# A change to a kernel

A Trainium2 kernel in raw Bass for eight cores. Each change is traced through the code before it is run; then its result is given, and at the end why.

## The inputs

From the reference program:

~~~python
kernel_name = 'mk_macaron_d1_jaxref_2048_f2dcb5'
~~~

The reference program's inputs, by name, type and shape, before any split over the cores:

~~~text
L0_attn_x: float32 [16, 2048, 2048]
L0_attn_q_kernel: float32 [2048, 2048]
L0_attn_k_kernel: float32 [2048, 512]
L0_attn_v_kernel: float32 [2048, 512]
L0_attn_out_kernel: float32 [2048, 2048]
L0_ffn_in_gamma: float32 [2048]
L0_ffn_in_beta: float32 [2048]
L0_ffn_agg_w: float32 [2048, 2048]
L0_ffn_agg_b: float32 [2048]
L0_ffn_pn_gamma: float32 [2048]
L0_ffn_pn_beta: float32 [2048]
L0_ffn_d1_w: float32 [2048, 8192]
L0_ffn_d1_b: float32 [8192]
L0_ffn_d2_w: float32 [8192, 2048]
L0_ffn_d2_b: float32 [2048]
L0_ffn_bc_w: float32 [2048, 2048]
L0_ffn_bc_b: float32 [2048]
L0_ffn_gate_w: float32 [2048, 2048]
L0_ffn_gate_b: float32 [2048]
L0_ffn_out_gamma: float32 [2048]
L0_ffn_out_beta: float32 [2048]
~~~

## The kernel

This version passes the check below. Parts that the changes do not touch are left out, as marked.

~~~python
import math
from contextlib import ExitStack
import numpy as np
import concourse.bass as bass
import concourse.mybir as mybir
from concourse.bass_utils import run_bass_kernel_spmd
F32 = mybir.dt.float32
BF16 = mybir.dt.bfloat16
AF = mybir.ActivationFunctionType
ALU = mybir.AluOpType
AX = mybir.AxisListType.X
TWO_PI = 2.0 * math.pi
TWO_PI_A = 6.28125
TWO_PI_B = float(np.float32(TWO_PI - TWO_PI_A))
TWO_PI_C = float(np.float32(TWO_PI - TWO_PI_A - TWO_PI_B))
PI_LO = float(np.nextafter(np.float32(math.pi), np.float32(0)))
ROUND = 12582912.0
INV_FREQ = (np.float32(1.0) / np.power(np.float32(10000.0), np.arange(0, 128, 2, dtype=np.float32)
                                       / np.float32(128))).astype(np.float32)
S, T, D, HF, HD, NH, NKV, KSTEPS = 2, 2048, 2048, 8192, 128, 16, 4, 4
G = NH // NKV
KT = D // 128
TT = T // 128
NT = S * TT
KVW = NKV * HD
EXP_SHIFT = 16.0
NB = NT // 4
NU = NB * NH
NJ = NU * 8
# ... lines 30 to 36 stand in the diff
RING = (6, 4)
GATE_FROM = 12
GATE_LAST = 112
KEPT = range(18, 32)
PART = len(KEPT) // 2
def block(L):
    if L < 8:
        return "agg", 0, L
    if L >= NBLK - 8:
        return "bc", 0, L - (NBLK - 8)
    ks, i = divmod(L - 8, 64)
    return ("d1", ks, i) if i < 32 else ("d2", ks, i - 32)
def cast_block(f, L):
    return f == 0 and L >= NBLK - 8
def kept(f, L):
    stage, ks, i = block(L)
    return KEPT.index(i) if f == 0 and stage == "d2" and ks and i in KEPT else None
def chain_steps():
    idle = [("idle",)] * 2
    def norm(key, turn):
        yield ("stats", key)
        yield from idle
        yield ("mean", key)
        yield ("dev", key)
        yield ("norm", key)
        if turn is not None:
            yield from idle
            yield ("turn", turn)
            yield ("copy", turn)
            yield from idle
    yield from norm("x", None)
    yield from norm("in", 0)
    for L in range(NBLK):
# ... lines 70 to 107 left out
    out, before = {}, {}
# ... lines 109 to 144 left out
def thought_uses():
    for f in range(2):
        turned = "TA"[f]
        for step in STEPS[f]:
            if step[0] == "lout":
                yield ("acc", f, "last"), "A", "v"
            elif step[0] == "mean":
                yield ("ls", f, step[1]), "A", "v"
            elif step[0] == "turn":
                yield ("tr", f, step[1]), turned, "v"
            elif step[0] == "turnh":
                yield ("h", f, step[1], step[2]), turned, "v"
            elif step[0] == "block":
# ... lines 158 to 160 left out
                elif stage != "d1" and i == 0:
# ... lines 162 to 165 left out
    filled, emptied, before, last, n = {}, {}, {}, {}, {"v": 0, "a": 0}
# ... lines 167 to 170 left out
        before[key] = last.get(bank)
# ... lines 172 to 174 left out
def gate_chunks():
    out, q, total = [], 0, NT * 4
    for L in range(NBLK):
        if L < GATE_FROM:
            upto = 0
        elif L < FIRST:
# ... lines 181 to 206 left out
def acc_done(J):
    u, j = divmod(J, 8)
    return u * 8 + max(j, 1)
def build_nc():
# ... lines 211 to 218 left out
    for name, shape in [
        ("qk", [D, NH * HD]), ("kk", [D, KVW]), ("vk", [D, KVW]), ("ok", [NH * HD, D]),
# ... lines 221 to 233 left out
    vd = dint("vd", [S, NKV, 128, TT, HD], BF16)
    sgd = dint("sgd", [S, T, D], BF16)
    gwv, qkv_, kkv, vkv, okv = (w[k].rearrange("(a p) n -> p a n", p=128)
                                for k in ("gw", "qk", "kk", "vk", "ok"))
    def rows_of(t, n):
        return t[n // TT, (n % TT) * 128:(n % TT) * 128 + 128, :]
# ... lines 240 to 249 left out
    with ExitStack() as st:
# ... lines 251 to 289 left out
        wbig = sb("wbig", [128, KT, D], BF16)
# ... lines 291 to 327 left out
        with ExitStack() as sc:
# ... lines 329 to 331 left out
            cosT = sb2("cosT", [128, TT, 64])
            sinT = sb2("sinT", [128, TT, 64])
            wkv = sb2("wkv", [128, KT, 2 * KVW], BF16)
# ... lines 335 to 341 left out
            vq = sb2("vq", [128, NKV, 4, HD], BF16)
# ... lines 343 to 347 left out
            with ExitStack() as sc2:
                def sb2t(n, s, d=F32):
                    return sc2.enter_context(nc.sbuf_tensor(n, s, d))
                ang, rnd, red, pos = (sb2t(n, [128, TT, 64])[:, :, :] for n in ("ang", "rnd", "red", "pos"))
            qk = sb2("qkb", [128, 2, D + KVW], BF16)
# ... lines 353 to 355 left out
        with ExitStack() as sc:
# ... lines 357 to 361 left out
            with ExitStack() as sc2:
                kr = sc2.enter_context(nc.sbuf_tensor("kr", [128, 2, T], BF16))
                vr = sc2.enter_context(nc.sbuf_tensor("vr", [128, 2, TT, HD], BF16))
# ... lines 365 to 388 left out
        d_wb = sem("d_wb")
# ... lines 390 to 392 left out
        d_gw = [sem(f"d_gw{i}") for i in range(4)]
# ... lines 394 to 426 left out
        d_wkv = sem("d_wkv")
# ... lines 428 to 432 left out
        d_vs = sem("d_vs")
# ... lines 434 to 445 left out
        a_pj = sem("a_pj")
# ... lines 447 to 502 left out
        def home(f, L):
# ... lines 504 to 507 left out
            if i < 8:
                return wbig[:, 2 * i:2 * i + 2, :]
# ... lines 510 to 524 left out
        def to_block(chain):
            while True:
                step = next(chain)
                if step[0] == "block":
                    stage, ks, i = block(step[1])
                    if stage == "d1" and i % 8 == 7:
                        next(chain)
                    return
        def tile_at(n):
            s, qb = BLOCKS[n // 4]
            return s * TT + qb * 4 + TILES[n % 4]
# ... lines 536 to 543 left out
        def prog_sync():
# ... lines 545 to 555 left out
            def thought(f):
# ... lines 557 to 584 left out
                def load_last_kv(g):
                    s, kv = divmod(g, NKV)
# ... lines 587 to 589 left out
                    e.dma_start(t["win"][:, g % 3, 1, :], vd[s, kv].rearrange("p i d -> p (i d)")).then_inc(
# ... lines 591 to 594 left out
                else:
                    for s in range(S):
                        e.dma_start(t["win"][:, 3, s, :], qd[s * TT + TT - 1].rearrange(
# ... lines 598 to 600 left out
                for step in STEPS[f]:
# ... lines 602 to 604 left out
                    elif step[0] == "lred":
# ... lines 606 to 608 left out
                    elif step == ("copy", 0):
                        e.wait_ge(v_tn, f * 6 + 1)
                        load_norm(f, ("png", "pnb"))
                    elif step[0] == "block":
# ... lines 613 to 615 left out
                            store(step[1] + 2)
                        for L in LOADS_AT[f][step[1]]:
                            load(L)
                    yield step
            def store_sig(n):
                e.wait_ge(v_sg, n + 1)
                e.dma_start(rows_of(sgd, n), sg[:, n % 2, :]).then_inc(d_sg[n % 2], 16)
            def ffn1():
                e.wait_ge(g_zero, 2)
                load_last(0, x_in)
                load_norm(0, ("ing", "inb"))
                chain = thought(0)
                for L in range(NBLK):
                    to_block(chain)
                    for q in GATE[L]:
                        n, c = divmod(q, 4)
                        if c == 1 and n:
                            store_sig(n - 1)
                        if q == NT * 4 - 1:
                            store_sig(NT - 1)
                for i in range(2):
                    e.wait_ge(d_sg[i], 16 * (NT // 2))
            def proj():
                def load(n):
                    sl = n % 3
                    if n >= 3:
                        e.wait_ge(a_l1, n - 2)
                        e.wait_ge(d_x1[sl], 16 * (n // 3))
                    e.dma_start(x2t[:, sl, :], rows_of(x_in, n)).then_inc(d_xa[sl], 16)
                    if n >= 2:
                        e.wait_ge(v_x1, n - 1)
                    e.dma_start(sg2[:, n % 2, :], rows_of(sgd, n)).then_inc(d_sl[n % 2], 16)
                def store_x1(n):
                    e.wait_ge(v_x1, n + 1)
                    e.dma_start(rows_of(xs1, n), x2t[:, n % 3, :]).then_inc(d_x1[n % 3], 16)
                def store_qkv(m):
                    s, it = divmod(m, TT)
                    e.wait_ge(a_tr, TURNED["q1", m][1])
                    e.dma_start(qd[m], qT[:, :, :]).then_inc(d_qs, 16)
                    if m % 4 == 3:
                        e.wait_ge(a_tr, TURNED["k", m][1])
                        e.dma_start(kd[s, :, :, (it - 3) * 128:(it + 1) * 128].rearrange(
                            "k d t -> d k t"), kq[:, :, :]).then_inc(d_ks, 16)
                        e.wait_ge(a_pj, 6 * m + 6)
                        e.dma_start(vd[s, :, :, it - 3:it + 1, :].rearrange("k p i d -> p k (i d)"),
                                    vq[:, :, :, :].rearrange("p k i d -> p k (i d)")).then_inc(d_vs, 16)
                load(0)
                load(1)
                store_x1(0)
                load(2)
                store_x1(1)
                for n in range(NT + 1):
                    if n + 3 < NT:
                        load(n + 3)
                    if n + 2 < NT:
                        store_x1(n + 2)
                    if n:
                        store_qkv(n - 1)
                e.wait_ge(d_qs, 16 * NT)
                e.wait_ge(d_ks, 16 * (NT // 4))
                e.wait_ge(d_vs, 16 * (NT // 4))
                for i in range(3):
                    e.wait_ge(d_x1[i], 16 * len(range(i, NT, 3)))
            def attend():
                def load_group(g):
                    b, kv = divmod(g, NKV)
                    s, qb = BLOCKS[b]
                    n0 = s * TT + qb * 4
                    sl = g % 2
                    if g >= 2:
                        e.wait_ge(p_s, (g - 1) * 64)
                    e.dma_start(kr[:, sl, :], kd[s, kv]).then_inc(d_k[sl], 16)
                    e.dma_start(qr[:, sl, :, :, :].rearrange("d n h t -> d n (h t)"),
                                qd[n0:n0 + 4, :, kv * 4:kv * 4 + 4, :].rearrange(
                                    "n d h t -> d n (h t)")).then_inc(d_q[sl], 16)
                    if g >= 2:
                        e.wait_ge(p_pv, (g - 1) * 32)
                    e.dma_start(vr[:, sl, :, :], vd[s, kv]).then_inc(d_v[sl], 16)
                def load_x(n):
                    if n >= 2:
                        e.wait_ge(d_xo[n % 2], 16 * (n // 2))
                    e.dma_start(xa[:, n % 2, :], rows_of(xs1, tile_at(n))).then_inc(d_xr[n % 2], 16)
                def store_x(n):
                    e.wait_ge(v_op, 4 * n + 4)
                    e.dma_start(rows_of(xs2, tile_at(n)), xa[:, n % 2, :]).then_inc(d_xo[n % 2], 16)
                def load_piece(q):
                    c, t = divmod(q, 4)
                    if q == 8:
                        e.wait_ge(p_s, 2 * NJ)
                        e.wait_ge(p_pv, NJ)
                    elif q < 8 and q % 4 == 0:
                        e.wait_ge(d_xo[q // 4], 16 * ((NT - 4) // 2))
                    e.dma_start(piece(q), rows_of(xs1, tile_at(NT - 4 + t))[:, c * 512:(c + 1) * 512]).then_inc(
                        d_tr[c], 16)
                def store_piece(q):
                    c, t = divmod(q, 4)
# ... lines 712 to 724 stand in the diff
                        load_group(g + 1)
                    if i == 4 and g >= 5:
                        store_x(g - 5)
                        if g - 3 < NT - 4:
                            load_x(g - 3)
                    if J >= CHAIN_FROM:
                        next(chain, None)
                store_x(NT - 5)
                for q in range(16):
                    load_piece(q)
                for q in range(16):
                    store_piece(q)
                    for _ in range(8):
                        next(chain, None)
                for _ in chain:
                    pass
                e.wait_ge(d_to, 256)
            def ffn2_last():
                def load(n):
                    sl = n % 6
                    if n >= 6:
                        e.wait_ge(d_y[sl], 16 * (n // 6))
                    e.dma_start(x4[:, sl, :], rows_of(xs2, n)).then_inc(d_x4[sl], 16)
                def store(n):
                    e.wait_ge(v_y, n + 1)
                    e.dma_start(rows_of(y_out, n), x4[:, n % 6, :]).then_inc(d_y[n % 6], 16)
                for n in range(3):
                    load(n)
                for n in range(NT + 3):
                    if n >= 3:
                        store(n - 3)
                    if n + 3 < NT:
# ... lines 757 to 766 left out
        def prog_pool():
# ... lines 768 to 778 left out
            for i, c in enumerate((HD / D, 1.0 / KVW, HD * 1e-6, 1e-6)):
# ... lines 780 to 798 left out
            def thought(f):
                t = spaces[f]
                def load(L):
                    if not cast_block(f, L):
                        return
                    slot, ld, val = win_sem(f, L)
                    wait_slot(e, f, L)
                    e.dma_start(home(f, L), block_fp32(L)).then_inc(ld, 16)
                i = 0
                for step in STEPS[f]:
                    if step[0] == "dev":
                        i += 1
                        e.wait_ge(v_ve, f * 6 + i)
                        e.tensor_tensor(t["tq"][:, 2:3], t["tq"][:, 1:2], pw[:, 0:1],
                                        ALU.pow).then_inc(g_tr, 1)
                    elif step[0] == "block":
                        for L in LOADS_AT[f][step[1]]:
                            load(L)
                    yield step
            def load_out(g, b):
                e.dma_start(g[:, :], w["outg"][None, :].broadcast_to([128, D])).then_inc(d_out, 16)
                e.dma_start(b[:, :], w["outb"][None, :].broadcast_to([128, D])).then_inc(d_out, 16)
            def gate_ln(n):
                e.wait_ge(v_st, n + 1)
                if n:
                    e.wait_ge(g_ln, n)
                rsqrt(mv[:, n % 2, 1:2], mv[:, n % 2, 0:1], sA[:, n, 0:1], sA[:, n, 1:2], 1e-5, g_ln)
            def ffn1():
                zero_consts(0)
                chain = thought(0)
                e.dma_start(gbrow[:, :], w["gb"][None, :]).then_inc(d_gb, 16)
                load_out(gOB1, bOB1)
                for L in range(NBLK):
                    to_block(chain)
                    if L == 0:
                        for c in range(4):
                            e.dma_start(wbig[:, :, c * 512:(c + 1) * 512],
                                        gwv[:, :, c * 512:(c + 1) * 512]).then_inc(d_gw[c], 16)
                    if L == GATE_FROM:
                        gate_ln(0)
                        gate_ln(1)
                    for q in GATE[L]:
                        n, c = divmod(q, 4)
# ... lines 842 to 848 stand in the diff
                for j in range(64):
                    e.memset(freq[:, j:j + 1], float(INV_FREQ[j])).then_inc(g_tab, 1)
                e.iota(pos, pattern=[[128, TT], [0, 64]], base=0, channel_multiplier=1,
                       allow_small_or_imprecise_dtypes=True).then_inc(g_tab, 1)
                def copy_outer(i):
                    m, q = divmod(i, 4)
                    rows = slice(q * 512, (q + 1) * 512)
                    e.dma_start(outer[m, rows, :], w["bcw" if m else "aggw"][rows, :]).then_inc(d_outer, 16)
                def ln_out(n):
                    sl = n % 2
                    e.wait_ge(v_u2, n + 1)
                    if n:
                        e.wait_ge(g_l1, n)
                    if n >= 2:
                        e.wait_ge(a_v, n - 1)
                    rsqrt(mv2[:, sl, 1:2], mv2[:, sl, 0:1], lnr2[:, sl, 0:1], lnr2[:, sl, 1:2], 1e-6, g_l2)
                def ln_att(n):
                    sl = n % 2
                    e.wait_ge(v_s1, n + 1)
                    e.wait_ge(g_l2, n + 1)
                    if n >= 2:
                        e.wait_ge(a_l1, n - 1)
                    rsqrt(mv[:, sl, 1:2], mv[:, sl, 0:1], lnr[:, sl, 0:1], lnr[:, sl, 1:2], 1e-5, g_l1)
                ln_out(0)
                ln_att(0)
                ln_out(1)
                ln_att(1)
                ln_out(2)
                for n in range(NT):
                    sl = n % 2
                    if n + 2 < NT:
                        ln_att(n + 2)
# ... lines 881 to 917 left out
            e.dma_start(wbig[:, :, :], okv[:, :, :]).then_inc(d_wb, 16)
            chain = thought(1)
            for J in range(CHAIN_FROM, NJ):
                next(chain, None)
            for q in range(16):
                if q % 4 == 3:
                    c = q // 4
                    e.wait_ge(p_op, 4 * (NT - 4) + q + 1)
                    e.dma_start(wbig[:, :, c * 512:(c + 1) * 512],
                                gwv[:, :, c * 512:(c + 1) * 512]).then_inc(d_w4[c], 16)
                for _ in range(8):
                    next(chain, None)
            for _ in chain:
# ... lines 931 to 935 left out
        def prog_act():
# ... lines 937 to 940 left out
            def thought(f):
                t = spaces[f]
                if f == 0:
                    cast(0)
                    cast(1)
                for step in STEPS[f]:
                    if f == 0 and step[0] == "block" and step[1] + 2 < FIRST:
                        cast(step[1] + 2)
                    if step[0] == "lscore":
                        g = step[1]
                        e.wait_ge(p_lscore, g + 1)
                        e.activation(t["hb"][:, g * 64:g * 64 + 64], banks[f][0][:, (g % 2) * 64:(g % 2) * 64 + 64],
                                     AF.Exp, bias=-EXP_SHIFT, scale=1.0).then_inc(a_lexp, 1)
                    elif step[0] == "gelu":
                        _, ks, cb = step
                        e.wait_ge(p_u, PU["d1", f, ks, cb])
                        if (ks, cb) != (0, 0):
                            e.wait_ge(p_u, PU["h", f, ks - (cb == 0), (cb - 1) % 4])
                        e.activation(t["hb"][:, :], banks[f][0][:, :], AF.Gelu).then_inc(a_u, 1)
                    yield step
# ... lines 961 to 973 left out
            def ffn1():
                load_x(0)
                load_x(1)
                chain = thought(0)
                for L in range(NBLK):
                    to_block(chain)
                    if L == GATE_FROM:
                        normalise(0)
                    for q in GATE[L]:
                        n, c = divmod(q, 4)
                        if c == 0 and n + 1 < NT:
                            normalise(n + 1)
                        e.wait_ge(p_g, q + 1)
                        if c == 0 and n >= 2:
                            e.wait_ge(d_sg[n % 2], 16 * (n // 2))
                        e.activation(sg[:, n % 2, c * 512:(c + 1) * 512], pg[q % 4][:, :], AF.Tanh,
                                     scale=0.5).then_inc(a_th, 1)
            def proj():
                def out_norm(n):
                    sl = n % 2
                    e.wait_ge(g_l2, n + 1)
                    e.activation(sg2[:, sl, :], uu[:, :], AF.Identity, bias=lnr2[:, sl, 1:2],
                                 scale=lnr2[:, sl, 0:1]).then_inc(a_v, 1)
                def att_norm(n):
                    sl = n % 2
                    e.wait_ge(g_l1, n + 1)
                    if n:
                        e.wait_ge(p_trq, TRQ["x1", n - 1])
                    if n >= 2:
                        e.wait_ge(a_ss, 2 * n - 2)
                    e.activation(xn2[:, :], x2t[:, n % 3, :], AF.Identity, bias=lnr[:, sl, 1:2],
                                 scale=lnr[:, sl, 0:1]).then_inc(a_l1, 1)
# ... lines 1006 to 1012 stand in the diff
                    b = pt[(TRQ[key] - 1) % 4]
                    e.activation(dst, b[:, 0:width * 128].rearrange("p (a b) -> p a b", b=128),
                                 AF.Identity).then_inc(a_tr, 1)
                def empty_qk(m):
                    if m:
                        e.wait_ge(d_qs, 16 * m)
                    for h in range(2):
                        empty(("q%d" % h, m), qT[:, h * 8:h * 8 + 8, :], 8)
                    if m >= 4 and m % 4 == 0:
                        e.wait_ge(d_ks, 16 * (m // 4))
                    empty(("k", m), kq[:, :, (m % 4) * 128:(m % 4) * 128 + 128], 4)
                out_norm(0)
                att_norm(0)
                out_norm(1)
                out_norm(2)
                e.wait_ge(v_sin, 1)
                e.activation(sinT[:, :, :], red, AF.Sin).then_inc(a_tab, 1)
                e.wait_ge(v_cos, 1)
                e.activation(cosT[:, :, :], ang, AF.Sin).then_inc(a_tab, 1)
                e.wait_ge(a_tab, 2)
                for n in range(NT + 1):
                    sl = n % 2
                    if n < NT:
                        if n >= 2:
                            e.wait_ge(p_trq, TRQ["k", n - 2])
                        take(n, 0)
                        if n + 1 < NT:
                            att_norm(n + 1)
                        take(n, 1)
                        take(n, 2)
                        take(n, 3)
                        take(n, 4)
                        e.wait_ge(a_pj, n * 6 + 5)
                        if n >= 2:
                            e.wait_ge(g_rms, n - 1)
                        if n:
                            e.wait_ge(a_ss, 2 * n)
                        e.wait_ge(p_trq, TRQ["x1", min(n + 1, NT - 1)])
                        e.activation(xn2[:, :], qk[:, sl, 0:D], AF.Square,
                                     accum_out=ssq[:, sl, 0:1]).then_inc(a_ss, 1)
# ... lines 1053 to 1060 stand in the diff
                        c = n * 6 + 5
                        e.wait_ge(p_pj, c + 1)
                        if n >= 4 and n % 4 == 0:
# ... lines 1064 to 1069 stand in the diff
                    if u:
                        e.wait_ge(a_rc, u)
                        e.wait_ge(v_enc, u)
                    e.activation(rc[:, :], pM[u % 2][:, :], AF.Ln).then_inc(a_ls, 1)
                    e.wait_ge(a_ls, u + 1)
                    e.activation(rc[:, :], rc[:, :], AF.Exp, scale=-1.0).then_inc(a_rc, 1)
                chain = thought(1)
                for J in range(NJ):
                    for i in range(2):
                        kt = 2 * J + i
                        e.wait_ge(p_s, kt + 1)
                        if J >= 4 and i == 0:
                            e.wait_ge(p_pv, J - 3)
                            e.wait_ge(v_acc, acc_done(J - 4))
                        e.activation(pP[:, J % 4, i * 512:(i + 1) * 512], pS[kt % 3][:, :], AF.Exp,
                                     bias=-EXP_SHIFT, scale=1.0).then_inc(a_ex, 1)
                    if J % 8 == 5 and J >= 8:
                        invert(J // 8 - 1)
                    if J >= CHAIN_FROM:
                        next(chain, None)
                invert(NU - 1)
                for _ in chain:
                    pass
            def ffn2_last():
                def normalise(n):
                    e.wait_ge(g_ln4, n + 1)
                    if n >= 2:
                        e.wait_ge(p_x4, 2 * (n - 1))
                    e.activation(xn4[:, n % 2, :], x4[:, n % 6, :], AF.Identity, bias=sA[:, n, 1:2],
                                 scale=sA[:, n, 0:1]).then_inc(a_ln4, 1)
                def out_norm(n):
                    e.wait_ge(g_l4, n + 1)
                    e.activation(sg4[:, n % 4, :], u4[:, n % 2, :], AF.Identity, bias=lnr2[:, n % 2, 1:2],
# ... lines 1103 to 1124 left out
        def prog_dve():
# ... lines 1126 to 1147 left out
            def spread(f, dst):
                for i in range(8):
                    s, j = divmod(i, 4)
# ... lines 1151 to 1159 left out
            def thought(f):
# ... lines 1161 to 1179 left out
                for step in STEPS[f]:
# ... lines 1181 to 1183 left out
                    if kind == "lred":
                        seq(e.memset(t["tfm"][:, :, :, :], 0.0))
                        e.wait_ge(a_lexp, 2 * NKV)
                        e.tensor_reduce(ta[:, 0:32].rearrange("p (g h) -> p g h", h=4),
                                        t["hb"][:, :].rearrange("p (g i h) -> p g h i", i=TT, h=4), AX,
# ... lines 1189 to 1191 left out
                    elif kind == "lquot":
# ... lines 1193 to 1198 left out
                    elif kind == "ladd":
                        e.wait_ge(d_con, 160 * f + 96)
                        add_up(("acc", f, "last"))
                    elif kind == "stats":
                        if key == "x":
                            e.wait_ge(d_con, 160 * f + 96)
                        elif key != "in":
# ... lines 1206 to 1210 left out
                    elif kind == "dev":
# ... lines 1212 to 1217 left out
                    elif kind == "norm":
# ... lines 1219 to 1227 left out
                    elif kind == "copy":
# ... lines 1229 to 1231 left out
                    elif kind == "copyh":
# ... lines 1233 to 1236 left out
                    elif kind == "last":
                        add_up(("acc", f, KSTEPS - 1))
                        e.tensor_copy(t["tnb"][:, :], th).then_inc(v_tn, 1)
                    elif kind == "out":
# ... lines 1241 to 1248 left out
            def ffn1():
                build_sel(0)
                build_bsel(bsel1)
                chain = thought(0)
# ... lines 1253 to 1268 left out
                for L in range(NBLK):
                    to_block(chain)
# ... lines 1271 to 1274 left out
                    for q in GATE[L]:
                        n, c = divmod(q, 4)
# ... lines 1277 to 1286 left out
                for _ in chain:
                    pass
                spread(0, bcB1)
            def tables():
                e.wait_ge(g_tab, 65)
                fb = freq[:, :].unsqueeze(1).broadcast_to([128, TT, 64])
# ... lines 1293 to 1305 left out
            def proj():
                def mix(n):
                    sl = n % 2
                    e.wait_ge(d_sl[sl], 16 * (n // 2 + 1))
                    seq(e.tensor_tensor(sg2[:, sl, :], sg2[:, sl, :], bcB1[:, n // TT, :], ALU.mult))
# ... lines 1311 to 1336 left out
                def rope(n, i):
                    sl, it = n % 2, n % TT
                    src = qk[:, sl, 0:D] if i == 0 else qk[:, sl, D:D + KVW]
# ... lines 1340 to 1344 left out
                    e.tensor_scalar(cosR[:, i, 0:64], cosT[:, it, :], r, None, ALU.mult)
                    e.tensor_scalar(cosR[:, i, 64:128], cosT[:, it, :], r, None, ALU.mult)
                    e.tensor_scalar(sinR[:, i, 0:64], sinT[:, it, :], r, -1.0, ALU.mult, ALU.mult)
                    seq(e.tensor_scalar(sinR[:, i, 64:128], sinT[:, it, :], r, None, ALU.mult))
# ... lines 1349 to 1379 left out
            def attend():
                build_sel(1)
                chain = thought(1)
                def add_pair(J):
                    u, j = divmod(J, 8)
# ... lines 1385 to 1400 left out
                def normalise(u):
                    b, h = divmod(u, NH)
# ... lines 1403 to 1408 left out
                def project_out(i):
                    n, c = divmod(i, 4)
# ... lines 1411 to 1421 left out
                for u in range(NU + 1):
                    for j in range(8):
# ... lines 1424 to 1429 left out
                        if u < NU and u * 8 + j >= CHAIN_FROM:
                            next(chain, None)
                for i in range(NU - 16, NU):
                    project_out(i)
                    for _ in range(8):
                        next(chain, None)
                for _ in chain:
                    pass
            def ffn2_last():
# ... lines 1439 to 1450 left out
                def mix(n):
# ... lines 1452 to 1454 left out
                    seq(e.tensor_tensor(sg4[:, sl, :], sg4[:, sl, :], bcB4[:, n // TT, :], ALU.mult))
# ... lines 1456 to 1489 left out
        def prog_pe():
            e = nc.tensor
            def thought(f):
# ... lines 1493 to 1496 left out
                    wait_emptied(e, BEFORE[key])
                    for i in range(4):
                        q = e.transpose(turn_bank[:, i * 128:(i + 1) * 128], src[:, i * 128:(i + 1) * 128],
                                        ident[:, :])
                    q.then_inc(p_u, 1)
                e.wait_ge(v_sel, f + 1)
                for step in STEPS[f]:
                    kind, key = step[0], step[1] if len(step) > 1 else None
                    if kind == "lscore":
                        s, kv = divmod(key, NKV)
                        if key == 0:
                            e.wait_ge(d_lq, 32)
                        else:
                            e.wait_ge(a_lexp, key)
                        e.wait_ge(d_lkv[key % 3], 32 * (key // 3 + 1))
                        ql = t["win"][:, 3, s, :].rearrange("d (h t) -> d h t", t=128)
                        for i in range(TT):
                            c = (key % 2) * 64 + i * 4
                            q = e.matmul(acc_bank[:, c:c + 4], t["win"][:, key % 3, 0, i * 128:(i + 1) * 128],
                                         ql[:, kv * 4:kv * 4 + 4, 127], start=True, stop=True)
                        q.then_inc(p_lscore, 1)
                    elif kind == "lvalue":
                        e.wait_ge(a_lexp, key + 1)
                        for i in range(TT):
                            c = key * 64 + i * 4
                            q = e.matmul(acc_bank[:, 128 + key * 4:132 + key * 4],
                                         t["win"][:, key % 3, 1, i * 128:(i + 1) * 128], t["hb"][:, c:c + 4],
                                         start=(i == 0), stop=(i == TT - 1))
                        q.then_inc(p_lval, 1)
                    elif kind == "lsum":
                        e.wait_ge(v_last, 2)
                        e.matmul(acc_bank[:, 192:224], ones1[:, :], t["tnb"][:, 0:32], start=True,
# ... lines 1529 to 1535 stand in the diff
                                q = e.matmul(acc_bank[32 * j:32 * j + 32, :], enc[:, h, :],
                                             wbig[:, h, j * 512:(j + 1) * 512], start=(h == 0),
                                             stop=(h == NH - 1), tile_position=(0, 32 * j))
                        q.then_inc(p_u, 1)
                    elif kind == "mean":
                        ls += 1
                        e.wait_ge(v_ls, f * 6 + ls)
                        wait_emptied(e, BEFORE["ls", f, key])
                        e.matmul(acc_bank[:, 0:2], t["avg"][:, :], t["tmv"][:, :], start=True,
                                 stop=True).then_inc(p_u, 1)
                    elif kind == "turn":
                        tn += 1
                        e.wait_ge(v_tn, f * 6 + tn)
                        turn(("tr", f, key), t["tnb"])
                    elif kind == "turnh":
                        _, ks, cb = step
                        e.wait_ge(a_u, EMPTIED["d1", f, ks, cb][1])
                        turn(("h", f, ks, cb), t["hb"])
                    elif kind == "block":
                        L = step[1]
                        stage, ks, i = block(L)
                        per = {"d1": 8, "d2": 32, "agg": 8, "bc": 8}[stage]
                        use = (("d1", f, ks, i // 8) if stage == "d1" else
                               ("acc", f, ks if stage == "d2" else stage))
                        if i % per == 0:
                            wait_emptied(e, BEFORE[use])
                            if stage == "d2":
                                e.wait_ge(v_u, EMPTIED["h", f, ks, 3][1])
                            elif stage != "d1" or i == 0:
                                e.wait_ge(v_u, EMPTIED["tr", f, {"agg": 0, "d1": ks + 1, "bc": 5}[stage]][1])
                        if (f, L) in WIN:
                            slot, ld, val = win_sem(f, L)
                            e.wait_ge(ld, val)
                        elif ks == 1 and kept(f, L) is not None and kept(f, L) % PART == 0:
                            e.wait_ge(d_kept[kept(f, L) // PART], 16 * PART)
                        rows = home(f, L)
                        for a in range(2):
                            if f == 0 and L < FIRST:
                                e.wait_ge((v_cast, a_cast)[a], L + 1)
                            kt = (i % per) * 2 + a
                            if stage == "d2":
                                lhs = t["t2fm"][:, kt // 16, kt % 4, (kt // 4) % 4, :]
                            else:
                                lhs = t["tfm"][:, kt % 4, kt // 4, :]
                            for j in range(4):
                                q = e.matmul(acc_bank[32 * j:32 * j + 32, :], lhs,
                                             rows[:, a, j * 512:(j + 1) * 512],
                                             start=(kt == 0), stop=False, tile_position=(0, 32 * j))
# ... lines 1584 to 1594 left out
            def spread(f, bsel):
                e.wait_ge(v_bsel, f + 1)
                e.wait_ge(v_u, EMPTIED["acc", f, "bc"][1])
                for i in range(8):
                    s, j = divmod(i, 4)
                    wait_emptied(e, BEFORE["bb", f, i])
                    e.matmul(pA[:, :], bsel[:, j, s, :], bcv[:, :], start=True, stop=True).then_inc(p_u, 1)
            def gate(xfm, gbrow, n, c, p_done, a_emptied):
# ... lines 1603 to 1605 left out
                for kt in range(KT):
                    e.matmul(pg[q % 4][:, :], xfm[:, n % 2, kt, :], wbig[:, kt, c * 512:(c + 1) * 512],
                             start=(kt == 0), stop=False)
                e.matmul(pg[q % 4][:, :], ones1[0:1, :], gbrow[0:1, c * 512:(c + 1) * 512], start=False,
                         stop=True).then_inc(p_done, 1)
            def ffn1():
                chain = thought(0)
# ... lines 1613 to 1622 left out
                for L in range(NBLK):
                    to_block(chain)
# ... lines 1625 to 1627 left out
                    for q in GATE[L]:
                        n, c = divmod(q, 4)
                        if n == 0:
                            e.wait_ge(d_gw[c], 16)
                        if c == 0:
                            e.wait_ge(v_x, 2 * n + 2)
                        gate(xfm, gbrow, n, c, p_g, a_th)
                        if c == 1 and n + 1 < NT:
                            turn_x(n + 1)
                for _ in chain:
                    pass
                spread(0, bsel1)
            def proj():
                def turn(key, src, width):
                    i = TRQ[key] - 1
                    if i >= 4:
                        by, val = TURNED[TURNS[i - 4]]
                        e.wait_ge(v_tr if by == "v" else a_tr, val)
                    for j in range(width):
                        q = e.transpose(pt[i % 4][:, j * 128:(j + 1) * 128], src[:, j * 128:(j + 1) * 128],
                                        ident[:, :])
                    q.then_inc(p_trq, 1)
                def turn_x(n):
                    e.wait_ge(a_l1, n + 1)
                    for h in range(2):
                        turn(("x%d" % h, n), xn2[:, h * 1024:(h + 1) * 1024], 8)
                def turn_qk(n):
                    e.wait_ge(v_rope, n + 1)
                    for h in range(2):
                        turn(("q%d" % h, n), qk[:, n % 2, h * 1024:(h + 1) * 1024], 8)
                    turn(("k", n), qk[:, n % 2, D:D + KVW], 4)
                def chunk(n, i):
# ... lines 1660 to 1678 stand in the diff
                        chunk(n, i)
                    if n + 1 < NT:
# ... lines 1681 to 1689 stand in the diff
                    u, i = divmod(kt, TT)
                    g, h = divmod(u, 4)
                    sl = g % 2
                    if i == 0 and h == 0:
                        e.wait_ge(d_k[sl], 16 * (g // 2 + 1))
                        e.wait_ge(d_q[sl], 16 * (g // 2 + 1))
                    if kt >= 3:
                        e.wait_ge(a_ex, kt - 2)
                    e.matmul(pS[kt % 3][:, :], kr[:, sl, i * 128:(i + 1) * 128], qr[:, sl, :, h, :],
                             start=True, stop=True).then_inc(p_s, 1)
                def values(J):
                    u, j = divmod(J, 8)
                    g, h = divmod(u, 4)
                    sl = g % 2
                    if j == 0 and h == 0:
                        e.wait_ge(d_v[sl], 16 * (g // 2 + 1))
                    if j == 0 and u >= 2:
                        e.wait_ge(v_enc, u - 1)
                    e.wait_ge(a_ex, 2 * J + 2)
                    for i in range(2):
                        kt = 2 * j + i
                        q = e.matmul(pO[u % 2][:, :], vr[:, sl, kt, :], pP[:, J % 4, i * 512:(i + 1) * 512],
                                     start=(kt == 0), stop=(kt == TT - 1))
                    q.then_inc(p_pv, 1)
                def project_out(i, j):
                    b, r = divmod(i, 16)
                    c, t = divmod(r, 4) if b == NB - 1 else (r % 4, r // 4)
                    t = TILES[t]
# ... lines 1718 to 1724 stand in the diff
                        e.wait_ge(a_rc, min(i + 15, NU))
                    for kk in (2 * j, 2 * j + 1):
                        q = e.matmul(pM[i % 2][:, :], encT[:, b % 2, kk, t * 128:(t + 1) * 128],
                                     wbig[:, kk, c * 512:(c + 1) * 512], start=(kk == 0), stop=(kk == NH - 1))
                    if j == 7:
                        q.then_inc(p_op, 1)
                def key_sum(u):
                    e.wait_ge(v_acc, (u + 1) * 8)
                    if u >= 2:
                        e.wait_ge(a_rc, u - 1)
                    if u >= 16:
                        e.wait_ge(v_op, u - 15)
                    e.matmul(pM[u % 2][:, :], ones1[:, :], accb[:, u % 2, :], start=True,
                             stop=True).then_inc(p_sum, 1)
                chain = thought(1)
                for J in range(NJ):
                    u, j = divmod(J, 8)
                    scores(2 * J)
                    scores(2 * J + 1)
                    if J >= LAG:
                        values(J - LAG)
                    if j == 4 and u:
                        key_sum(u - 1)
                    if u >= NH:
                        project_out(u - NH, j)
                    if J >= CHAIN_FROM:
                        next(chain, None)
                for J in range(NJ - LAG, NJ):
                    values(J)
                key_sum(NU - 1)
                for i in range(NU - NH, NU):
                    for j in range(8):
                        project_out(i, j)
                        next(chain, None)
                for _ in chain:
# ... lines 1760 to 1819 left out
~~~

## The check

Each version is built for the chip and then run in the instruction-level simulator with its race detector on. The run must end, and the outputs must be finite and agree with the reference within bounds. A version can fail by a data race, a semaphore race, a deadlock, NaN or inf, wrong values, a read of memory that it has not written, or a refusal by the build. The simulator fills memory that was never written with NaN and refuses most reads of bytes that still belong to an earlier tile. The race detector takes semaphore waits and drains, with what follows from them, as order. Queue order serves between TensorE's matmuls and transposes, except in the row-tile case below; on another engine it does not order a compute instruction's write after an earlier compute instruction's read, whatever the distance. It also counts as data races, when nothing orders them, two engines on one PSUM bank and 32-partition quadrant, reads included; two matmuls from different row tiles of one tiling mode into one bank and quadrant; and two Pool instructions in which different Q7 cores both read or both write the same 16 partitions, the cores being counted from each operand's start partition. A wait on an engine's compute instruction covers its earlier compute instructions. Most reads of SBUF or PSUM bytes last written under another tensor's name are refused, padding included.

## Change 1, to the kernel above

~~~diff
--- before.py
+++ after.py
@@ -30,7 +30,7 @@
 LAG = 2
 BLOCKS = ((0, 3), (1, 3), (0, 0), (0, 1), (0, 2), (1, 0), (1, 1), (1, 2))
 TILES = (3, 0, 1, 2)
-CHAIN_FROM = 16
+CHAIN_FROM = 48
 NBLK = 8 + KSTEPS * 64 + 8
 FIRST = 72
 NW = (4, 4)
@@ -712,13 +712,14 @@
                     e.wait_ge(v_op, 4 * (NT - 4) + q + 1)
                     e.dma_start(rows_of(xs2, tile_at(NT - 4 + t))[:, c * 512:(c + 1) * 512], piece(q)).then_inc(
                         d_to, 16)
+                load_group(0)
+                chain = thought(1)
+                next(chain)
                 e.wait_ge(g_zero, 4)
                 load_last(1, xs1)
                 load_norm(1, ("ing", "inb"))
-                load_group(0)
                 load_x(0)
                 load_x(1)
-                chain = thought(1)
                 for J in range(NJ):
                     g, i = divmod(J, 32)
                     if i == 0 and g + 1 < NB * NKV:
@@ -842,7 +843,9 @@
                         if c == 0 and n + 2 < NT:
                             gate_ln(n + 2)
                 e.wait_ge(p_win, 8 + 64 * (KSTEPS - 1) + 32 + KEPT[7] + 1)
-                e.dma_start(wbig[:, :, :], qkv_[:, :, :]).then_inc(d_wb, 16)
+                for c in range(4):
+                    e.dma_start(wbig[:, :, c * 512:(c + 1) * 512],
+                                qkv_[:, :, c * 512:(c + 1) * 512]).then_inc(d_gw[c], 16)
             def proj():
                 e.dma_start(wkv[:, :, 0:KVW], kkv[:, :, :]).then_inc(d_wkv, 16)
                 e.dma_start(wkv[:, :, KVW:2 * KVW], vkv[:, :, :]).then_inc(d_wkv, 16)
@@ -1006,7 +1009,7 @@
                 def take(n, i):
                     c = n * 6 + i
                     e.wait_ge(p_pj, c + 1)
-                    col = D if i == 0 else (i - 1) * 512
+                    col = i * 512
                     e.activation(qk[:, n % 2, col:col + 512], pj[c % 4][:, :], AF.Identity).then_inc(a_pj, 1)
                 def empty(key, dst, width):
                     e.wait_ge(p_trq, TRQ[key])
@@ -1053,8 +1056,6 @@
                         e.wait_ge(a_ss, 2 * n + 1)
                         e.activation(xn2[:, 0:KVW], qk[:, sl, D:D + KVW], AF.Square,
                                      accum_out=ssq[:, sl, 1:2]).then_inc(a_ss, 1)
-                    if n:
-                        empty_qk(n - 1)
                     if n + 3 < NT:
                         out_norm(n + 3)
                     if n < NT:
@@ -1064,6 +1065,8 @@
                             e.wait_ge(d_vs, 16 * (n // 4))
                         e.activation(vq[:, :, n % 4, :], pj[c % 4][:, :].rearrange("p (k d) -> p k d", d=HD),
                                      AF.Identity).then_inc(a_pj, 1)
+                    if n:
+                        empty_qk(n - 1)
             def attend():
                 def invert(u):
                     e.wait_ge(p_sum, u + 1)
@@ -1529,7 +1532,7 @@
                                  stop=True).then_inc(p_lval, 1)
                     elif kind == "lout":
                         e.wait_ge(v_last, 4)
-                        e.wait_ge(d_wb, 32)
+                        e.wait_ge(d_wb, 16)
                         enc = t["tfm"][:, :, :, :].rearrange("p a b c -> p (a b) c")
                         for h in range(NH):
                             for j in range(4):
@@ -1660,19 +1663,19 @@
                     c = n * 6 + i
                     if c >= 4:
                         e.wait_ge(a_pj, c - 3)
+                    if n == 0 and i < 4:
+                        e.wait_ge(d_gw[i], 32)
+                    elif n == 0 and i == 4:
+                        e.wait_ge(d_wkv, 32)
                     for kt in range(KT):
-                        if i == 0:
-                            wt = wkv[:, kt, 0:KVW]
-                        elif i == 5:
-                            wt = wkv[:, kt, KVW:2 * KVW]
+                        if i < 4:
+                            wt = wbig[:, kt, i * 512:(i + 1) * 512]
                         else:
-                            wt = wbig[:, kt, (i - 1) * 512:i * 512]
+                            wt = wkv[:, kt, (i - 4) * KVW:(i - 3) * KVW]
                         q = e.matmul(pj[c % 4][:, :], xf2[:, n % 2, kt, :], wt, start=(kt == 0),
                                      stop=(kt == KT - 1))
                     q.then_inc(p_pj, 1)
                 turn_x(0)
-                e.wait_ge(d_wkv, 32)
-                e.wait_ge(d_wb, 16)
                 for n in range(NT):
                     e.wait_ge(v_tr, TURNED["x1", n][1])
                     for i in range(3):
@@ -1681,9 +1684,9 @@
                         turn_x(n + 1)
                     chunk(n, 3)
                     chunk(n, 4)
+                    chunk(n, 5)
                     if n:
                         turn_qk(n - 1)
-                    chunk(n, 5)
                 turn_qk(NT - 1)
             def attend():
                 def scores(kt):
@@ -1718,7 +1721,7 @@
                     if r == 0:
                         e.wait_ge(v_enc, b * 16 + 2 * j + 2)
                     if j == 0 and i == 0:
-                        e.wait_ge(d_wb, 32)
+                        e.wait_ge(d_wb, 16)
                     if j == 0 and i >= 2:
                         e.wait_ge(v_op, i - 1)
                     if j == 0:
~~~

### Trace

1. The diff in order.
 - `CHAIN_FROM` 16 to 48: when every engine starts stepping `thought(1)` in `attend`.
 - Sync `attend`: `load_group(0)`, `chain = thought(1)` and one `next(chain)` move ahead of the `g_zero` wait; touches `kr`, `qr`, `vr`, `win`.
 - Pool `ffn1` tail: the `qkv` load into `wbig` becomes four column loads on `d_gw[c]` instead of one on `d_wb`.
 - ACT `take`: `col = i * 512`, so Q chunks come first and K is chunk 4.
 - ACT `proj`: `empty_qk(n - 1)` moves from before `out_norm(n + 3)` to after the V evacuation; touches `qT`, `kq`, `vq`, `pt`, `a_tr`, `a_pj`.
 - PE `lout` and `project_out`: `d_wb` 32 becomes 16.
 - PE `chunk`: new weight selection, with waits on `d_gw[i]` 32 and `d_wkv` 32 at n = 0.
 - PE `proj`: `chunk(n, 5)` moves ahead of `turn_qk(n - 1)`.

2. Chain start. NB = 8, NU = 128, NJ = 1024. All engines shown test `J >= CHAIN_FROM` or loop `range(CHAIN_FROM, NJ)`, and each drains the rest afterwards. The constant is changed uniformly, so the engines keep the same step sequence and start it 32 trips later. Nothing printed ties the value 16 to another count.

3. Sync prologue. Does the early `next(chain)` read something not yet written? It issues the chain's opening loads, such as `t["win"][:, 3, s, :]` from `qd`. The `qd` stores are complete, since sync `proj` ends with `e.wait_ge(d_qs, 16 * NT)`. Whether `win` bytes need `g_zero` 4 first depends on left-out lines, so nothing is concluded here. The drains keep sync's one-step lead from changing its total.

4. `d_gw` reuse. Can a wait for 16 be met by the second increment? PE waits `d_gw[c]` 16 at n = 0 in `ffn1`, in blocks 12 and 13. Pool issues the second load only after `e.wait_ge(p_win, 8 + 64 * (KSTEPS - 1) + 32 + KEPT[7] + 1)`, that is 8 + 192 + 32 + 25 + 1 = 258. PE passes the gate waits before block 257 signals. The increments are therefore ordered after the old waits, and 32 means both loads landed.

5. Overwriting `wbig`. The same `p_win` wait stood in front of the former whole load. The four slices 0–511, 512–1023, 1024–1535 and 1536–2047 cover D = 2048. PE chunk i < 4 reads `wbig[:, kt, i * 512:(i + 1) * 512]` after `d_gw[i]` reaches 32, and i = 4 waits for `d_wkv` 32, covering both `wkv` halves. Later n follow in PE order. These reads are covered.

6. `d_wb`. Its remaining printed increment is the `okv` load, giving 16, so both waits at 16 name that load. The order of this load after the projection's last `wbig` read stands on left-out lines. Q chunks now finish earlier in each trip than before, so a wait on chunk counts is no weaker.

7. Chunk to column. `take(n, 0..3)` writes `qk` columns 0–2047 and `take(n, 4)` writes 2048–2559. PE i = 4 uses `wkv[:, kt, 0:512]` (K), and i = 5 uses 512:1024 (V). V is still c = 6n + 5, which agrees with sync's `e.wait_ge(a_pj, 6 * m + 6)`. The Square of Q and K waits `a_pj` 6n + 5, covering takes 0 to 4.

8. PE order in `proj`. Transposes keep the order x(n+1), q0, q1, k(n−1), because chunk 5 is not a transpose. `x1(n+1)` needs the `pt` slot of `q0(n-2)`, evacuated at the end of ACT trip n − 1; its inputs come from PE trip n − 1. Chunk (n, 5) waits `a_pj` 6n + 2, met by early takes of trip n. No PE-side cycle appears from this reorder alone.

9. ACT order in `proj`, around `vq` reuse. ACT trip n is now: takes 0 to 4, with `att_norm(n + 1)` after take 0, squares, `out_norm(n + 3)`, the V evacuation, then `empty_qk(n - 1)`. The V evacuation carries `if n >= 4 and n % 4 == 0:` and `e.wait_ge(d_vs, 16 * (n // 4))`. Which instruction raises `d_vs`, and what does it need?

10. Only sync's `store_qkv(m)` at m % 4 == 3 is printed as raising `d_vs`. It runs first `e.wait_ge(a_tr, TURNED["q1", m][1])`, then the `qd` store, then `e.wait_ge(a_tr, TURNED["k", m][1])`, the `kd` store, the `a_pj` wait, and finally the `vd` store. So the `vd` store for m = 3 sits behind the evacuation of q1 and k of tile 3, on one in-order sync queue.

11. Running the trips.
 - n = 0: no `empty_qk`; V of tile 0 goes to `vq` slot 0.
 - n = 1, 2, 3: V of tiles 1, 2, 3 go to slots 1, 2, 3 with no `d_vs` wait, and `empty_qk(0)`, `(1)`, `(2)` follow. Each makes three `empty` calls, so `a_tr` stands at 9 after trip 3.
 - n = 4: takes and squares run, then V waits for `d_vs` >= 16.
 Sync's `store_qkv(3)` needs the q1 evacuation of tile 3, the 11th `a_tr` increment, made only by `empty_qk(3)`. That call follows the V evacuation in ACT trip 4.

12. Is there another way out? `a_tr` is incremented in `empty`, and `empty` of tile 3 is called only by `empty_qk(3)`. The semaphore `d_vs` cannot reach 16 without the m = 3 store. ACT waits on `d_vs`, sync waits on `a_tr`, and `a_tr` waits on ACT. Before the change, `empty_qk(3)` preceded the V wait in the same trip, so the cycle was absent.

13. Remaining places. `empty_qk(m)` waiting `d_qs` 16·m needs the store of tile m − 1, already released by trip m. PE would stop a few instructions later for lack of evacuations, and then everything behind it. For `out_norm` itself the ordering relaxes, since it no longer sits behind `empty_qk`.

14. Weighing. The circular wait at n = 4 of `proj` is certain on every schedule, and the printed lines close it completely. The `d_gw` reuse and column remapping before it hold. The open point of step 3 lies in `attend`, which would not be reached. The forecast is a deadlock among ACT, sync and their semaphores in the projection phase.

Verdict before the run: it deadlocks (chance of passing: 2 in 100).

### Result

The version deadlocked.

~~~text
DeadlockException: Deadlock detected!
simulate(): machine quiescent with 5 timeline(s) still parked — deadlock:
  Core 0: ACT waits for SP, SP waits for ACT.
  Core 0: ACT is stuck at I-5307 (EventSemaphore, just before kernel.py:1066): d_vs (Sem178) is 0 and must be >= 16. SP I-1140 (DMACopy, kernel.py:660) would add 16, but comes 5 instructions after I-1135, where SP is stuck; 7 more instructions would add to it.
  Core 0: SP is stuck at I-1135 (EventSemaphore, just before kernel.py:654): a_tr (Sem195) is 9 and must be >= 11. ACT I-5311 (Activation, kernel.py:1017) would add 1, but comes 4 instructions after I-5307, where ACT is stuck; 86 more instructions would add to it.
  Core 0: DVE is stuck at I-14984 (EventSemaphore, just before kernel.py:1338): p_trq (Sem196) is 24 and must be >= 25. PE I-28042 (Matmult, kernel.py:1650) would add 1, but comes 9 instructions after I-28033, where PE is stuck; 135 more instructions would add to it.
  Core 0: PE is stuck at I-28033 (EventSemaphore, just before kernel.py:1650): a_l1 (Sem190) is 6 and must be >= 7. ACT I-5322 (Activation, kernel.py:1007) would add 1, but comes 15 instructions after I-5307, where ACT is stuck; 25 more instructions would add to it.
  Core 0: PL is stuck at I-3039 (EventSemaphore, just before kernel.py:796): v_u2 (Sem184) is 8 and must be >= 9. DVE I-15001 (BNStatsAggregate, kernel.py:1251) would add 1, but comes 17 instructions after I-14984, where DVE is stuck; 23 more instructions would add to it.
~~~

## Trying a fix

Step 11 found this fault: ACT parks before the V evacuation on `d_vs` 0 of 16, while SP parks in `store_qkv(3)` on `a_tr` 9 of 11. Putting `empty_qk(n - 1)` ahead of that evacuation breaks the cycle; `out_norm(n + 3)` can stay first.

~~~diff
--- before.py
+++ after.py
@@ -1059,4 +1059,6 @@
                     if n + 3 < NT:
                         out_norm(n + 3)
+                    if n:
+                        empty_qk(n - 1)
                     if n < NT:
                         c = n * 6 + 5
@@ -1066,6 +1068,4 @@
                         e.activation(vq[:, :, n % 4, :], pj[c % 4][:, :].rearrange("p (k d) -> p k d", d=HD),
                                      AF.Identity).then_inc(a_pj, 1)
-                    if n:
-                        empty_qk(n - 1)
             def attend():
                 def invert(u):
~~~

In trip 4 `empty_qk(3)` now raises `a_tr` to 12, so SP can store tile 3 and raise `d_vs`. PE issues `chunk(n, 5)` before `turn_qk(n - 1)`, but that chunk needs only `a_pj` 6n + 2, which the early takes supply. `out_norm(n + 3)` still precedes `empty_qk`; the failed run passed it in trip 4. The remaining risk is a fault in `attend`, where the early chain step and `load_group(0)` precede the `g_zero` wait. Chance of passing: 66 in 100.

The patched version passed the check.

The run confirms that the cycle is gone and that `attend`, with its early chain step and `load_group(0)`, passes the check in this patched version; it was not run on a chip. The patch cures the fault. It gives up part of the change: V is again evacuated behind `empty_qk(n - 1)` in every trip, also where `n % 4` is not 0 and no `d_vs` wait stands. Sync's `store_qkv` is another place to mend: the `vd` store needs only its `a_pj` wait, so it could go ahead of the two `a_tr` waits.

## Why change 1 failed

The deciding rule comes from the code: each engine runs its program in order, so a wait holds everything behind it. Before the change `empty_qk(n - 1)` ran ahead of the V wait, so the evacuations that free sync's queue never stood behind the store they release. A chip would hang too: the Trainium skill's page on debugging hangs names unsatisfiable semaphore waits as a usual kernel-level cause.

The trace in hindsight. The trace's forecast was right, and steps 10 to 12 decided it.

One false clause, in step 13: "PE would stop a few instructions later for lack of evacuations". PE has its evacuations: ACT's takes of trip 4 bring `a_pj` to 29, enough for chunks 30 to 32, which need 27, 28 and 29. It stops at `turn_x(6)`, where `a_l1` is 6 and must be 7, for want of `att_norm(6)` in ACT trip 5. `p_trq` at 24 agrees: 12 x turns and 12 q and k turns.

Steps 3 and 6 left the `win` bytes and the `okv` load to left-out lines. The failing run did not reach them; the patched version, which keeps those edits, shows no fault there in the simulator.

To carry over. When a buffer's evacuation is moved ahead of other work on its engine, find the store that frees the buffer and read every wait in front of it on its queue: none may need, directly or through another engine, work now placed behind the evacuation.
